# A change to a kernel

A Trainium2 kernel in raw Bass. Each change is traced through the code before it is run; then its result is given, and at the end why.

## The inputs

From the reference program:

~~~python
kernel_name = 'mk_prb_d2_jaxref_r8_49ae02'
~~~

The reference program's inputs, by name, type and shape:

~~~text
L0_attn_x: float32 [32, 256, 128]
L0_attn_W_qkv: float32 [128, 384]
L0_attn_b_qkv: float32 [384]
L0_attn_W_out: float32 [128, 128]
L0_attn_b_out: float32 [128]
L0_attn_rel_emb_k: float32 [129, 8]
L0_attn_rel_emb_v: float32 [129, 8]
L0_ffn_Wg: float32 [16, 128]
L0_ffn_We_gate: float32 [16, 64, 128]
L0_ffn_We_up: float32 [16, 64, 128]
L0_ffn_We_down: float32 [16, 128, 64]
L0_ffn_Ws_gate: float32 [256, 128]
L0_ffn_Ws_up: float32 [256, 128]
L0_ffn_Ws_down: float32 [128, 256]
L0_ffn_Wsg: float32 [1, 128]
L1_attn_q_w: float32 [128, 128]
L1_attn_k_w: float32 [128, 128]
L1_attn_v_w: float32 [128, 128]
L1_attn_o_w: float32 [128, 128]
L1_ffn_router_w: float32 [16, 128]
L1_ffn_router_b: float32 [16]
L1_ffn_w1: float32 [16, 128, 512]
L1_ffn_b1: float32 [16, 512]
L1_ffn_w2: float32 [16, 512, 128]
L1_ffn_b2: float32 [16, 128]
~~~

## The kernel

This version passes the check below. Parts that the changes do not touch are left out, as marked.

~~~python
import math
from contextlib import ExitStack
import numpy as np
import concourse.bass as bass
from concourse import mybir
from concourse.alu_op_type import AluOpType as ALU
F32 = mybir.dt.float32
BF16 = mybir.dt.bfloat16
F32R = mybir.dt.float32r
I32 = mybir.dt.int32
U32 = mybir.dt.uint32
ACT = mybir.ActivationFunctionType
AX = mybir.AxisListType
P = 128
S = 256
D = 128
# ... lines 17 to 23 left out
NK = E * HID // P + SH // P
# ... lines 25 to 37 left out
def program(nc, io, nb, cap):
    T = nb * S
    NT = T // P
    SLOTS = E * cap
    JT = cap // P
    ctx = ExitStack()
    with ctx:
# ... lines 45 to 48 left out
        packed = nc.dram_tensor("packed", (SLOTS + 2 * T, D), F32).ap()
# ... lines 50 to 58 left out
        cview, at = {}, 0
# ... lines 60 to 79 left out
        q_bias = sb("q_bias", [P, 4])
        with ExitStack() as pa:
# ... lines 82 to 94 left out
            M_ps = bank_a("ffn_front")
# ... lines 96 to 133 left out
            turned = sema("xnT_ready")
# ... lines 135 to 158 left out
            def _(sp):
# ... lines 160 to 177 left out
                for half in range(2):
                    sp.dma_start(rel_k[half * D // 2:(half + 1) * D // 2, :],
                                 bass.AP(tensor=ek.tensor, offset=0, ap=[[0, H // 2], [n, C], [1, n]])).then_inc(load_sem, 16)
                sp.wait_ge(ext_sem, 48)
                sp.dma_start(rel_v[:, :], bass.AP(tensor=rel_v_ext.tensor, offset=0, ap=[[C, P], [1, (S + P) * C]])).then_inc(load_sem, 16)
# ... lines 183 to 200 left out
            def _(pool):
                pool.wait_ge(load_sem, LOADS)
                for p in range(-1, NP):
                    for k in range(NK):
                        n = NK * p + k
                        if p >= 0:
# ... lines 207 to 209 left out
                            pool.tensor_tensor(hid[p % 2][:, k, :], hid[p % 2][:, k, :], gate_bc[m % 3][:, :], ALU.mult).then_inc(hid_done, 1)
                        if p + 1 < NP and k == 3:
                            pool.wait_ge(xn_done, p + 2)
                            here = residual[:, TP * (p + 1):TP * (p + 2), :]
                            pool.tensor_tensor(here, here, rview["bout"].unsqueeze(1).to_broadcast((P, TP, D)), ALU.add).then_inc(bout_added, 1)
# ... lines 215 to 222 left out
            def _(act):
                act.wait_ge(load_sem, LOADS)
                for p in range(-1, NP):
                    for k in range(NK):
                        n = NK * p + k
                        if p >= 0:
# ... lines 229 to 231 left out
                            act.activation(th[n % 2][:, :], G_ps[n % 2][:, :], ACT.Tanh, scale=0.5).then_inc(th_done, 1)
                            if k <= NCHUNK:
# ... lines 234 to 238 left out
                                act.copy(gate_bc[m % 3][:, :], B_ps[:, :]).then_inc(gate_moved, 1)
                        if p + 1 < NP:
                            new = (p + 1) % 2
                            if k == 4:
                                act.wait_ge(turned, p + 2)
# ... lines 244 to 246 left out
                                act.copy(xnT[new][:, :], M_ps[:, :]).then_inc(xnT_moved, 1)
# ... lines 248 to 250 left out
                                act.copy(xnT2[new][:, 0, :].bitcast(F32R), xnT[new][:, :]).then_inc(upper_done, 1)
                            if k == 8:
                                act.wait_ge(gap_done, p + 2)
                                act.activation(ex[:, :], gap[:, :], ACT.Exp)
                                act.activation(sg[:, :], logit[:, :, E], ACT.Tanh, scale=0.5).then_inc(ex_done, 1)
                            if k == 9:
                                act.wait_ge(gatesT_ready, p + 2)
                                act.copy(gatesT[new][:, :].bitcast(F32R), M_ps[0:2 * NG, :]).then_inc(gatesT_moved, 1)
            @block.vector
            def _(dve):
# ... lines 261 to 277 left out
                def newton():
                    link(dve.tensor_tensor(a, y, y, ALU.mult))
                    link(dve.scalar_tensor_tensor(c, a, -0.5, v, ALU.mult, ALU.mult))
                    link(dve.scalar_tensor_tensor(y, c, 1.5, y, ALU.add, ALU.mult))
                def normal_end(p):
                    if p >= 1:
                        dve.wait_ge(turned, p)
# ... lines 285 to 288 left out
                def top_two(p):
                    dve.wait_ge(routed, p + 1)
                    dve.tensor_copy(logit[:, :, :], M_ps[:, 0:TP * NG].rearrange("p (t e) -> p t e", e=NG)).then_inc(logits_moved, 1)
# ... lines 292 to 331 left out
                    dve.tensor_tensor(q_bias[:, :], cview["head_scale"], wview["bq"].to_broadcast((P, 4)), ALU.mult)
# ... lines 333 to 337 left out
                def add_ffn(p):
# ... lines 339 to 341 left out
                    dve.tensor_tensor(here, here, D_ps[p % 2][:, :].rearrange("p (t d) -> p t d", d=D), ALU.add).then_inc(added, 1)
                for p in range(-1, NP):
                    for k in range(NK):
                        n = NK * p + k
                        if p >= 0:
# ... lines 347 to 351 left out
                            dve.tensor_tensor(hid[p % 2][:, k, :], ga[n % 2][:, :], U_ps[n % 2][:, :], ALU.mult).then_inc(hid_raw, 1)
# ... lines 353 to 372 left out
            def _(pe):
                pe.wait_ge(load_sem, LOADS)
                def front(p, k):
                    if k == 4:
# ... lines 377 to 381 left out
                        ins.then_inc(turned, 1)
# ... lines 383 to 440 left out
        with ExitStack() as pm:
            def sm(name, shape, dt=F32):
                return pm.enter_context(nc.sbuf_tensor(name, shape, dt))
            def bank_m(name, n=1):
                return pm.enter_context(nc.psum_tensor(name, [P, 512 * n], F32))
            def semm(name):
                return pm.enter_context(nc.semaphore(name + "_m"))
            TP = 4
            UB = 8
            NU0 = UB * nb
            LEAD = 4
# ... lines 452 to 455 left out
            M_ps = bank_m("projected0")
            xt = [sm(f"xt0_{i}", [P, S]) for i in range(2)]
            q_of = [sm(f"q0_heads{i}", [P, 4, S]) for i in range(2)]
            k_of = [sm(f"k0_sides{i}", [P, 2, S]) for i in range(2)]
            v_of = [sm(f"v0_heads{i}", [P, KT, 4, D]) for i in range(2)]
            rel_s = [sm(f"rel_s{i}", [P, 4, 3 * R]) for i in range(2)]
            bias = [[sm(f"rel_bias{qt}_{i}", [P, 4, S]) for i in range(3)] for qt in range(2)]
            neg = [sm(f"neg_scores0_{i}", [P, 4, S]) for i in range(2)]
            low = [sm(f"low0_{i}", [P, 4]) for i in range(3)]
            probs = [sm(f"probs0_{i}", [P, 4, S]) for i in range(3)]
# ... lines 466 to 473 stand in the diff
            ctxT = sm("ctxT0", [P, S])
            z = sm("z0", [P, 2, 512])
            xn2 = [sm(f"xn2_{i}", [P, TP, D]) for i in range(2)]
            xn2T = sm("xn2T", [P, TP * P])
            stats = sm("stats1", [P, TP, 6])
            mv = sm("mv1", [P, TP, 2])
            nw = sm("nw1", [P, 4, TP])
# ... lines 481 to 502 left out
            scat = sm("scat", [P, TP, 2], U32)
            xt_in = [semm(f"xt_in{i}") for i in range(2)]
            zeros_set = semm("zeros_set")
            started = semm("counts_cleared")
            spare_full = semm("spare_full")
            spare_free = semm("spare_free")
            scored = semm("scores_ready")
            rel_moved = semm("relative_scores_moved")
            rel_written = [semm(f"relative_scores_written{i}") for i in range(2)]
            bias_in = [[semm(f"bias_in{qt}_{i}") for i in range(3)] for qt in range(2)]
            bias_zeroed = semm("bias_zeroed")
            lowest = semm("lowest_ready")
            exped = semm("probs_ready")
            turned = semm("probsT_ready")
            moved0 = semm("probsT_first_half_moved")
            moved1 = semm("probsT_second_half_moved")
            valued = semm("values_ready")
# ... lines 520 to 528 stand in the diff
            xn2T_stored = semm("xn2T_stored")
            gap_done = semm("gap_done")
            ex_done = semm("ex_done")
            chosen_done = semm("chosen_done")
            slots_done = semm("slots_done")
            rows_known = semm("rows_known")
            scattered = semm("scattered")
            BANDS = (((0, R, 3 * R, 0, 2 * R), (0, 0, 3 * R, 0, 3 * R)), ((3 * R, 0, 3 * R, R, 4 * R), (3 * R, 0, 2 * R, 2 * R, 4 * R)))
            def bias_of(u):
                return bias[u % UB // 4][u % 4 % 3]
            def bias_sem(u):
                return bias_in[u % UB // 4][u % 4 % 3]
            def bias_reads(u):
                qt, i = u % UB // 4, u % 4
                return sum(1 for v in range(u + 1) if v % UB // 4 == qt and v % 4 % 3 == i % 3)
            def bias_before(u):
                older = [v for v in range(max(0, u - UB - 4), u) if v % UB // 4 == u % UB // 4 and v % 4 % 3 == u % 4 % 3]
                return older[-1] if older else None
            job_list = [(-8, "q", 0), (-7, "k", 0), (-6, "v", 0)]
# ... lines 548 to 557 stand in the diff
                    job_list.append((s, "v", b + 1))
                if r == 7 and odd and 3 <= b < nb + 3:
                    job_list.append((s, "xn2T", (b - 3) // 2))
                if r == 4 and not odd and 4 <= b < nb + 4:
                    job_list.append((s, "router1", (b - 4) // 2))
                if r == 7 and not odd and 4 <= b < nb + 4:
                    job_list.append((s, "prefix", (b - 4) // 2))
                if r == 5 and 1 <= b <= nb:
                    job_list.append((s, "turn_a", b - 1))
                if r == 6 and 1 <= b <= nb:
                    job_list.append((s, "turn_b", b - 1))
            job_no = {}
            for _, name, b in job_list:
                job_no[name, b] = 1 + sum(1 for other, _ in job_no if other != "turn_a")
            jobs_at = {}
            for s, name, b in job_list:
                jobs_at.setdefault(s, []).append((name, b))
# ... lines 575 to 577 left out
            def _(sp):
                sp.dma_start(xt[0][:, :], xnT0[0]).then_inc(xt_in[0], 16)
                sp.dma_start(xt[1][:, :], xnT0[1]).then_inc(xt_in[1], 16)
                def write_relative(u):
                    where = rel_rows[u % UB]
                    sp.wait_ge(rel_moved, u + 1)
# ... lines 584 to 589 left out
                def read_bias(u):
# ... lines 591 to 594 left out
                    if bias_before(u) is not None:
                        sp.wait_ge(lowest, 4 * (bias_before(u) + 1))
# ... lines 597 to 601 left out
                def store_xn2T(p):
                    sp.wait_ge(spare_free, job_no["xn2T", p])
                    sp.dma_start(xnT1[2 * p:2 * p + 2].rearrange("b p s -> p b s"),
                                 xn2T[:, :].rearrange("p (b s) -> p b s", b=2)).then_inc(xn2T_stored, 16)
                for u in range(NU0):
# ... lines 607 to 609 left out
                    b, r = divmod(u, UB)
                    if r == 6 and b + 2 < nb:
                        sp.wait_ge(spare_full, job_no["v", b])
# ... lines 613 to 615 left out
                read_bias(NU0 - 1)
# ... lines 617 to 620 left out
            def _(pool):
                for qt in range(2):
                    for i in range(3):
                        pool.memset(bias[qt][i][:, :, :], 0.0).then_inc(bias_zeroed, 1)
                for i in range(2):
                    pool.memset(v_of[i][:, :, :, :], 0.0).then_inc(zeros_set, 1)
                def rows_of(p):
                    pool.wait_ge(slots_done, p + 1)
                    if p >= 1:
                        pool.wait_ge(scattered, 128 * p)
                    pool.tensor_tensor(scat_f[:, :, :], dumpk[:, :, :], sk[:, :, :], ALU.add).then_inc(rows_known, 1)
# ... lines 632 to 665 stand in the diff
                            ins = act.activation(k_of[b % 2][:, i, :], M_ps[:, 0:S], ACT.Identity, bias=key_bias[:, i:i + 1])
                        ins.then_inc(spare_free, 1)
                    if name == "xn2T":
                        act.wait_ge(spare_full, job_no[name, b])
# ... lines 670 to 677 stand in the diff
                            act.wait_ge(valued, u - 7)
# ... lines 679 to 691 stand in the diff
                    for name, b in jobs_at.get(s - 1, ()):
                        move(name, b)
                        if name == "router1":
                            act.wait_ge(gap_done, b + 1)
                            act.activation(ex[:, :], gap[:, :], ACT.Exp).then_inc(ex_done, 1)
            @block.vector
            def _(dve):
# ... lines 699 to 708 left out
                def normal_begin():
# ... lines 710 to 712 left out
                    link(dve.tensor_scalar(v, mv[:, :, 1], EPS, None, ALU.add))
                    link(dve.tensor_scalar(a.bitcast(I32), v.bitcast(I32), 1, None, ALU.logical_shift_right))
                    link(dve.tensor_scalar(y.bitcast(I32), a.bitcast(I32), -1.0, float(MAGIC), ALU.mult, ALU.add))
                def newton():
                    link(dve.tensor_tensor(a, y, y, ALU.mult))
                    link(dve.scalar_tensor_tensor(c, a, -0.5, v, ALU.mult, ALU.mult))
                    link(dve.scalar_tensor_tensor(y, c, 1.5, y, ALU.add, ALU.mult))
                def normal_end(p):
                    if p >= 2:
                        dve.wait_ge(scattered, 128 * (p - 1))
# ... lines 723 to 726 left out
                def top_two(p):
                    n = job_no["router1", p]
                    dve.wait_ge(spare_full, n)
                    dve.tensor_tensor(logit[:, :, :], M_ps[:, 0:TP * E].rearrange("p (t e) -> p t e", e=E),
                                      rview["brouter1"].unsqueeze(1).to_broadcast((P, TP, E)), ALU.add).then_inc(spare_free, 1)
                    dve.wait_ge(spare_free, n)
# ... lines 733 to 744 left out
                    dve.tensor_tensor(chosen[:, :, :], oh[:, :, 0, :], oh[:, :, 1, :], ALU.add).then_inc(chosen_done, 1)
                def top_softmax(p):
# ... lines 747 to 749 left out
                    link(dve.tensor_tensor(gk[:, :, 1], gk[:, :, 0], ex[:, :], ALU.mult))
                def slots(p):
                    n = job_no["prefix", p]
                    dve.wait_ge(spare_full, n)
                    dve.tensor_copy(before[:, :, :], M_ps[:, 0:(TP + 1) * E].rearrange("p (t e) -> p t e", e=E)).then_inc(spare_free, 1)
                    dve.wait_ge(spare_free, n)
                    link(dve.tensor_tensor(pos[:, :, :], before[:, 0:TP, :], counts[:, :].unsqueeze(1).to_broadcast((P, TP, E)), ALU.add))
                    dve.tensor_tensor(counts[:, :], counts[:, :], before[:, TP, :], ALU.add)
                    link(dve.tensor_tensor(posk[:, :, :, :], oh[:, :, :, :], pos[:, :, :].unsqueeze(2).to_broadcast((P, TP, 2, E)), ALU.mult))
                    link(dve.tensor_reduce(pk[:, :, :], posk[:, :, :, :], AX.X, ALU.add))
                    link(dve.tensor_scalar(kept[:, :, :], pk[:, :, :], float(cap), None, ALU.is_lt))
                    link(dve.scalar_tensor_tensor(slot[:, :, :], idx[:, :, :], float(cap), pk[:, :, :], ALU.mult, ALU.add))
                    if p >= 1:
                        dve.wait_ge(rows_known, 2 * p)
                    link(dve.tensor_tensor(sk[:, :, :], slot[:, :, :], kept[:, :, :], ALU.mult))
                    dve.tensor_copy(slot_ids[:, TP * p:TP * (p + 1), :], sk[:, :, :])
                    link(dve.tensor_tensor(dumpk[:, :, :], dump_at[:, :, :], kept[:, :, :], ALU.mult))
                    link(dve.tensor_tensor(dumpk[:, :, :], dump_at[:, :, :], dumpk[:, :, :], ALU.subtract))
                    dve.tensor_scalar(dump_at[:, :, :], dump_at[:, :, :], float(TP * P), None, ALU.add).then_inc(slots_done, 1)
                def slot_weights(p):
                    link(dve.tensor_tensor(gk2[:, :, :], gk[:, :, :], kept[:, :, :], ALU.mult))
                    link(dve.tensor_tensor(den[:, :], gk2[:, :, 0], gk2[:, :, 1], ALU.add))
                    link(dve.tensor_scalar(den[:, :], den[:, :], 1e-9, None, ALU.add))
                    link(dve.reciprocal(den[:, :], den[:, :]))
                    link(dve.tensor_tensor(slot_w[:, TP * p:TP * (p + 1), :], gk2[:, :, :],
                                           den[:, :].unsqueeze(2).to_broadcast((P, TP, 2)), ALU.mult))
                dve.tensor_copy(dump_at[:, :, :], cview["dump"].rearrange("p (i k) -> p i k", k=2))
                dve.memset(counts[:, :], 0.0).then_inc(started, 1)
# ... lines 778 to 784 stand in the diff
                        for j in range(4):
                            dve.tensor_tensor_reduce(neg[s % 2][:, j, :], S_ps[:, 512 * j:512 * j + S], bias_of(s)[:, j, :],
# ... lines 787 to 801 stand in the diff
                        if g >= 2:
                            dve.wait_ge(spare_full, job_no["turn_b", g // 2 - 1])
                        dve.tensor_tensor(z[:, g % 2, :].rearrange("p (a q) -> p a q", q=4),
                                          RV_ps[:, :].rearrange("p (a q) -> p a q", q=4),
                                          cview["mask_rel"].unsqueeze(1).to_broadcast((P, P, 4)), ALU.mult).then_inc(rel_masked, 1)
                    b, r = divmod(s, UB)
                    if 1 <= b <= nb:
                        if r == 1:
# ... lines 810 to 816 stand in the diff
                            dve.tensor_copy(rinv_c[:, :, :, :].rearrange("p t h c -> p (t h) c"),
                                            rinv[:, :, :].rearrange("p t h -> p (t h)").unsqueeze(2).to_broadcast((P, 2 * H, C))
                                            ).then_inc(inverted, 1)
                    for name, b in jobs_at.get(s - 1, ()):
                        if name == "v":
                            dve.wait_ge(spare_full, job_no[name, b])
                            if b < 2:
# ... lines 824 to 826 left out
                            for kt in range(KT):
                                to = v_of[b % 2][:, kt, :, :]
                                ins = dve.tensor_tensor(bass.AP(tensor=to.tensor, offset=to.offset, ap=[to.ap[0], [D + C, 4], [32, 4], [1, C]]),
                                                        M_ps[:, kt * D:(kt + 1) * D].rearrange("p (j i c) -> p i j c", i=4, c=C),
                                                        rview["bv"].rearrange("p (j i c) -> p i j c", i=4, c=C), ALU.add)
                            ins.then_inc(spare_free, 1)
                        if name == "turn_b":
                            n = job_no[name, b]
                            dve.wait_ge(spare_full, n)
                            dve.wait_ge(ctx_moved, b + 1)
                            link(dve.tensor_tensor(ctx_all[:, :], M_ps[:, 0:S], ctx_s[:, :], ALU.add))
                            dve.tensor_tensor(ctxT[:, :], ctx_all[:, :], M_ps[:, S:2 * S], ALU.mult).then_inc(spare_free, 1)
                        if name == "out":
                            n = job_no[name, b]
                            here = residual[:, 2 * b:2 * b + 2, :]
                            dve.wait_ge(spare_full, n)
                            dve.tensor_tensor(here, here, M_ps[:, 0:S].rearrange("p (a d) -> p a d", a=2), ALU.add).then_inc(spare_free, 1)
                            dve.wait_ge(spare_free, n)
                        if name == "router1":
                            top_two(b)
                        if name == "prefix":
                            slots(b)
# ... lines 849 to 864 stand in the diff
                        top_softmax(p)
                    p = (b - 5) // 2
                    if b >= 5 and b % 2 == 1 and p < nb // 2 and r == 1:
                        slot_weights(p)
                dve.wait_ge(chain, links[0])
            @block.tensor
            def _(pe):
                def project(name, b):
                    n = job_no[name, b]
                    if n > 1 and name != "turn_b":
                        pe.wait_ge(spare_free, n - 1)
                    if name == "q":
                        pe.wait_ge(xt_in[b % 2], 16 * (b // 2 + 1))
                        ins = pe.matmul(M_ps[:, 0:S], wview["wqkv"][:, 0:D], xt[b % 2][:, :], start=True, stop=True)
                    if name == "k":
                        ins = pe.matmul(M_ps[:, 0:S], wview["wqkv"][:, D:2 * D], xt[b % 2][:, :], start=True, stop=True)
                    if name == "v":
                        for i in range(KT):
                            ins = pe.matmul(M_ps[:, i * D:(i + 1) * D], xt[b % 2][:, i * P:(i + 1) * P], wview["wqkv"][:, 2 * D:3 * D],
                                            start=True, stop=True)
                    if name in ("turn_a", "turn_b"):
                        pe.wait_ge(rel_masked, 2 * b + 2)
                        if name == "turn_a":
                            pe.wait_ge(inverted, b + 1)
                            for qt in range(2):
                                pe.matmul(M_ps[:, S + qt * P:S + (qt + 1) * P], rinv_c[:, qt, :, :].rearrange("p h c -> p (h c)"), ident,
# ... lines 891 to 900 left out
                    if name == "out":
                        pe.wait_ge(spare_free, job_no["turn_b", b])
                        for i in range(2):
                            ins = pe.matmul(M_ps[:, i * D:(i + 1) * D], ctxT[:, i * P:(i + 1) * P], wview["wout"], start=True, stop=True)
                    if name == "xn2T":
                        pe.wait_ge(xn2_done, b + 1)
                        for i in range(TP):
                            ins = pe.transpose(M_ps[:, i * P:(i + 1) * P], xn2[b % 2][:, i, :], ident)
                    if name == "router1":
                        pe.wait_ge(spare_free, job_no["xn2T", b])
                        for i in range(TP):
                            ins = pe.matmul(M_ps[:, i * E:(i + 1) * E], xn2T[:, i * P:(i + 1) * P], wview["wrouter1"], start=True, stop=True)
                    if name == "prefix":
                        pe.wait_ge(chosen_done, b + 1)
                        earlier, every = tri[:, 0:P], tri[:, P:2 * P]
                        for i in range(TP + 1):
                            o = M_ps[:, i * E:(i + 1) * E]
                            for k in range(i):
                                ins = pe.matmul(o, every, chosen[:, k, :], start=(k == 0), stop=(i == TP and k == TP - 1))
                            if i < TP:
                                ins = pe.matmul(o, earlier, chosen[:, i, :], start=(i == 0), stop=True)
                    if name != "turn_a":
                        ins.then_inc(spare_full, 1)
                def score(u):
                    b, i, qt = u // UB, u % 4, u % UB // 4
                    if u % UB == 0:
# ... lines 927 to 944 stand in the diff
                        if u >= 1:
                            pe.wait_ge(moved1, u)
                    else:
                        pe.wait_ge(moved0, u + 1)
                    for j in range(4):
                        ins = pe.transpose(PT_ps[:, j * P:(j + 1) * P], probs[u % 3][:, j, kt * P:(kt + 1) * P], ident)
                    ins.then_inc(turned, 1)
                def value(u):
                    b, i, qt = u // UB, u % 4, u % UB // 4
                    pe.wait_ge(moved1, u + 1)
                    if u % UB == 0:
                        pe.wait_ge(spare_free, job_no["v", b])
# ... lines 957 to 965 left out
                def relative_value(g, part):
                    qt = g % 2
                    if part == 0:
                        pe.wait_ge(moved1, 4 * g + 4)
                        if g >= 1:
                            pe.wait_ge(rel_masked, g)
                    for G in (2 * part, 2 * part + 1):
                        for kt in range(KT):
                            for t in range(4):
                                q0 = 16 * G + 4 * t
                                y0 = P * kt - P * qt - q0 + S - 4
                                ins = pe.matmul(RV_ps[32 * t:32 * t + 32, 64 * G:64 * G + 64], rel_v[:, C * y0:C * y0 + 32],
                                                probsT[:, qt, :, kt, :, q0:q0 + 4], start=(kt == 0), stop=(kt == KT - 1),
                                                skip_group_check=True)
                    if part == 3:
                        ins.then_inc(rel_valued, 1)
                for s in STEPS:
                    if 0 <= s - 1 < NU0:
# ... lines 984 to 1004 stand in the diff
        v_of = [sb(f"v1_heads{i}", [P, KT, 4, D]) for i in range(2)]
        one_of = sb("ones_heads", [P, 4, 32])
        zeros_set = sem("zeros_set")
        ones_set = sem("ones_set")
        alibi_built = sem("alibi_built")
        with ExitStack() as pc:
# ... lines 1011 to 1033 left out
            with nc.Block() as block:
# ... lines 1035 to 1044 left out
                def _(sp):
                    sp.dma_start(b2[:, :, :].rearrange("p e d -> p (e d)"), io["b2"].partition_broadcast(P)).then_inc(b2_in, 16)
                    def body(e, i, first):
                        if not first:
                            sp.wait_ge(down, (e - 1) * NQ)
                        sp.dma_start(xe[i][:, :, :], packed_t[bass.ds(e, 1)].rearrange("a p j d -> p (a j) d")).then_inc(loaded[i], 16)
                        sp.dma_start(w1[i][:, :], io["w1"][bass.ds(e, 1)].rearrange("a p f -> p (a f)")).then_inc(loaded[i], 16)
                        sp.dma_start(w2[i][:, :, :], io["w2"][bass.ds(e, 1)].rearrange("a (m p) d -> p (a m) d", p=P)).then_inc(loaded[i], 16)
# ... lines 1053 to 1082 left out
                def _(act):
                    def body(e, i, first):
                        for q, (j0, n) in enumerate(QT):
                            for f in range(FT):
# ... lines 1087 to 1089 left out
                                act.activation(he[:, f, j0 * P:(j0 + n) * P], U_ps[f][:, 0:n * P], ACT.Gelu,
                                               bias=b1e[i][:, f:f + 1]).then_inc(gelu, 1)
                    b1v = wview["b1"].rearrange("p (e f) -> p e f", f=FT)
                    def with_bias(e, i, first):
                        act.copy(b1e[i][:, :], b1v[:, bass.ds(e, 1), :].rearrange("p a f -> p (a f)")).then_inc(b1_moved, 1)
# ... lines 1095 to 1098 left out
                def _(dve):
                    dve.wait_ge(b2_in, 16)
                    def body(e, i, first):
# ... lines 1102 to 1106 left out
                        for q, (j0, n) in enumerate(QT):
# ... lines 1108 to 1110 left out
                            dve.tensor_tensor(ye[i][:, j0:j0 + n, :], Y_ps[(i * NQ + q) % 2][:, 0:n * D].rearrange("p (j d) -> p j d", d=D),
                                              b2[:, bass.ds(e, 1), :].to_broadcast((P, n, D)), ALU.add).then_inc(y_moved, 1)
                    experts(dve, body)
                @block.gpsimd
                def _(pool):
                    def body(e, i, first):
                        pool.wait_ge(y_moved, (e + 1) * NQ)
                        pool.dma_start(out_t[bass.ds(e, 1)].rearrange("a p j d -> p (a j) d"), ye[i][:, :, :]).then_inc(stored[i], 16)
# ... lines 1119 to 1124 left out
                    for h in range(H):
                        pool.tensor_scalar(alibi[:, h, :], cview["distance"], float(SLOPES[h]), None, ALU.mult).then_inc(alibi_built, 1)
# ... lines 1127 to 1129 left out
        with ExitStack() as pb:
# ... lines 1131 to 1139 left out
            M_ps = bank_b("projected1")
            xt = [sbb(f"xt1_{i}", [P, S]) for i in range(2)]
            q_of = [sbb(f"q1_heads{i}", [P, 4, S]) for i in range(2)]
            kT = [sbb(f"kT1_{i}", [P, S]) for i in range(2)]
            neg = [sbb(f"neg_scores1_{i}", [P, 4, S]) for i in range(3)]
            low = [sbb(f"low1_{i}", [P, 4]) for i in range(3)]
            probs = [sbb(f"probs1_{i}", [P, 4, S]) for i in range(3)]
# ... lines 1147 to 1157 left out
            scored = semb("scores_ready")
            lowest = semb("lowest_ready")
            exped = semb("probs_ready")
            turned = semb("probsT_ready")
# ... lines 1162 to 1164 left out
            inverted = semb("inverse_sums_ready")
            normed = semb("context_ready")
            spare_full = semb("spare_full")
            spare_free = semb("spare_free")
# ... lines 1169 to 1171 left out
            UB = 8
# ... lines 1173 to 1179 left out
            job_list = [(-2, "qk", 0), (-1, "v", 0)]
# ... lines 1181 to 1185 left out
            job_no = {(name, b): n + 1 for n, (_, name, b) in enumerate(job_list)}
# ... lines 1187 to 1191 left out
            def store(sp, b):
                sp.wait_ge(spare_free, job_no["out", b])
# ... lines 1194 to 1196 left out
            def _(sp):
                for b in range(nb):
                    if b >= 2:
                        sp.wait_ge(spare_full, job_no["v", b - 2])
# ... lines 1201 to 1208 left out
            def _(pool):
                def gather(b):
                    for i in range(2):
                        for k in range(2):
                            pool.indirect_dma_start(out=expert_rows[b % 2][:, i, k, :], out_offset=None, in_=expert_out,
                                                    in_offset=bass.IndirectOffsetOnAxis(ap=slot_ids[:, 2 * b + i, k:k + 1], axis=0)
                                                    ).then_inc(gathered[b % 2], 16)
                gather(0)
                for b in range(nb):
# ... lines 1218 to 1224 left out
                    pool.tensor_tensor(weighted[:, :, :, :], expert_rows[b % 2][:, :, :, :],
                                       slot_w[:, 2 * b:2 * b + 2, :].unsqueeze(3).to_broadcast((P, 2, 2, D)),
                                       ALU.mult).then_inc(rows_weighted, 1)
                    pool.wait_ge(rows_weighted, b + 1)
                    pool.tensor_tensor(with_one[:, :, :], weighted[:, :, 0, :], residual[:, 2 * b:2 * b + 2, :],
                                       ALU.add).then_inc(one_added, 1)
                    pool.wait_ge(one_added, b + 1)
                    if b >= 2:
                        pool.wait_ge(spare_free, job_no["out", b - 2])
                    pool.tensor_tensor(with_two[b % 2][:, :, :], with_one[:, :, :], weighted[:, :, 1, :],
                                       ALU.add).then_inc(both_added, 1)
            @block.scalar
            def _(act):
                def move(name, b):
                    n = job_no[name, b]
                    if name == "qk":
# ... lines 1241 to 1243 left out
                        act.copy(kT[b % 2][:, :], M_ps[:, S:2 * S]).then_inc(spare_free, 1)
                    elif name == "v":
# ... lines 1246 to 1254 left out
                        ins.then_inc(spare_free, 1)
                for s in STEPS:
                    if 0 <= s < NU1:
                        w = width(s)
                        if s >= 3:
                            act.wait_ge(turned, s - 2 + wide_before(s - 2))
                        for j in range(4):
                            act.wait_ge(lowest, 4 * s + j + 1)
                            act.activation(probs[s % 3][:, j, 0:w], neg[s % 3][:, j, 0:w], ACT.Exp,
                                           bias=low[s % 3][:, j:j + 1], scale=-1.0).then_inc(exped, 1)
                    u = s - 1
                    if 0 <= u < NU1 and half_of(u) == 1:
                        act.wait_ge(turned, u + 1 + wide_before(u + 1))
                        if u >= 3:
                            act.wait_ge(valued, u - 2)
                        act.copy(probsT[u % 3][:, 1, :, :].rearrange("p g q -> p (g q)"), PT_ps[1][:, :]).then_inc(moved1, 1)
# ... lines 1271 to 1273 left out
            def _(dve):
                for s in STEPS:
                    if s >= 6 and s % 4 == 2 and s // 4 - 1 < 2 * nb:
                        g = s // 4 - 1
                        dve.wait_ge(valued, 4 * (g + 1))
                        dve.reciprocal(rinv[g % 2][:, :], O_ps[:, P:2 * P]).then_inc(inverted, 1)
                        dve.wait_ge(inverted, g + 1)
                        if g >= 4:
                            dve.wait_ge(spare_full, job_no["out", g // 2 - 2])
                        dve.tensor_tensor(ctxT[g // 2 % 2][:, g % 2 * P:(g % 2 + 1) * P], O_ps[:, 0:P], rinv[g % 2][:, :],
                                          ALU.mult).then_inc(normed, 1)
                    if 0 <= s < NU1:
                        w, i = width(s), s % 4
                        dve.wait_ge(scored, s + 1)
                        if s == 0:
                            dve.wait_ge(alibi_built, H)
                        if s >= 3:
                            dve.wait_ge(exped, 4 * (s - 2))
                        for j in range(4):
                            dve.tensor_tensor_reduce(neg[s % 3][:, j, 0:w], S_ps[j][:, 0:w],
                                                     alibi[:, 4 * j + i, S - w:S], 1.0, 3e38, ALU.add, ALU.min,
                                                     low[s % 3][:, j:j + 1]).then_inc(lowest, 1)
                    u = s - 1
                    if 0 <= u < NU1:
                        dve.wait_ge(turned, u + 1 + wide_before(u))
# ... lines 1299 to 1301 left out
                    for name, b in jobs_at.get(s - 1, ()):
                        if name == "out":
                            dve.wait_ge(spare_full, job_no[name, b])
# ... lines 1305 to 1307 left out
                            dve.tensor_tensor(total[b % 2][:, :, :], M_ps[:, 0:S].rearrange("p (a d) -> p a d", a=2),
                                              with_two[b % 2][:, :, :], ALU.add).then_inc(spare_free, 1)
            @block.tensor
            def _(pe):
                def project(name, b):
                    n = job_no[name, b]
                    if n > 1:
                        pe.wait_ge(spare_free, n - 1)
# ... lines 1316 to 1329 left out
                def score(u):
                    b, w, i, q0 = u // UB, width(u), u % 4, half_of(u) * P
                    if u % UB == 0:
                        pe.wait_ge(spare_free, job_no["qk", b])
                    if u >= 1:
                        pe.wait_ge(lowest, 4 * u)
                    for j in range(4):
                        rows = slice(32 * j, 32 * j + 32)
                        ins = pe.matmul(S_ps[j][:, 0:w], q_of[b % 2][rows, i, q0:q0 + P],
                                        kT[b % 2][rows, 0:w], start=True, stop=True)
                    ins.then_inc(scored, 1)
                def turn(u):
                    pe.wait_ge(exped, 4 * (u + 1))
                    for kt in range(half_of(u) + 1):
# ... lines 1344 to 1349 left out
                        ins.then_inc(turned, 1)
                def value(u):
# ... lines 1352 to 1359 left out
                    if u % UB == 0:
                        pe.wait_ge(spare_free, job_no["v", b])
# ... lines 1362 to 1381 left out
def shape_constants(nb, cap):
    T = nb * S
# ... lines 1384 to 1407 left out
def kernel(**inputs):
# ... lines 1409 to 1411 left out
    nb = a["L0_attn_x"].shape[0]
    T = nb * S
    cap = capacity(T)
    wqkv, bqkv = a["L0_attn_W_qkv"], a["L0_attn_b_qkv"]
    w = {
        "wqkv": wqkv,
        "wout": a["L0_attn_W_out"],
        "wdown": np.concatenate([a["L0_ffn_We_down"].transpose(0, 2, 1).reshape(E * HID, D), a["L0_ffn_Ws_down"].T],
                                axis=0).reshape(NK, P, D).transpose(1, 0, 2).reshape(P, NK * D),
# ... lines 1421 to 1445 left out
~~~

## The check

Each version is built for the chip and then run in the instruction-level simulator with its race detector on. The run must end, and the outputs must be finite and agree with the reference within bounds. A version can fail by a data race, a semaphore race, a deadlock, NaN or inf, wrong values, a read of memory that it has not written, or a refusal by the build. The simulator fills memory that was never written with NaN and refuses most reads of bytes that still belong to an earlier tile. The race detector takes semaphore waits and drains, with what follows from them, as order. Queue order serves between TensorE's matmuls and transposes, except in the row-tile case below; on another engine it does not order a compute instruction's write after an earlier compute instruction's read, whatever the distance. It also counts as data races, when nothing orders them, two engines on one PSUM bank and 32-partition quadrant, reads included; two matmuls from different row tiles of one tiling mode into one bank and quadrant; and two Pool instructions in which different Q7 cores both read or both write the same 16 partitions, the cores being counted from each operand's start partition. A wait on an engine's compute instruction covers its earlier compute instructions. Most reads of SBUF or PSUM bytes last written under another tensor's name are refused, padding included.

## Change 1, to the kernel above

~~~diff
--- before.py
+++ after.py
@@ -466,8 +466,7 @@
             probsT = sm("probsT0_s", [P, 2, 4, KT, 4, P])
             ctx_s = sm("ctx_s", [P, S])
             sums = [sm(f"sums0_{i}", [P, 2, 4, 4]) for i in range(2)]
-            half1 = [sm(f"half1_{i}", [P, 4, P]) for i in range(2)]
-            half2 = [sm(f"half2_{i}", [P, 4, P // 2]) for i in range(2)]
+            q_raw = sm("q0_raw", [P, S])
             rinv = sm("rinv0", [P, 2, H])
             rinv_c = sm("rinv0_c", [P, 2, H, C])
             ctx_all = sm("ctx_all", [P, S])
@@ -520,9 +519,8 @@
             rel_valued = semm("relative_values_ready")
             rel_masked = semm("relative_values_masked")
             ctx_moved = semm("context_moved")
-            halved = semm("probs_halved")
-            summed = semm("probs_quartered")
-            reduced = semm("sums_ready")
+            rel_scored = semm("relative_scores_ready")
+            q_ready = semm("query_heads_ready")
             inverted = semm("inverse_sums_ready")
             chain = semm("dve_chain")
             xn2_done = semm("xn2_done")
@@ -548,10 +546,10 @@
             for s in range(0, UB * (nb + 4)):
                 b, r = divmod(s, UB)
                 odd = b % 2 == 1
-                if r == 0 and 2 <= b < nb + 2:
+                if r == 0 and b + 1 < nb:
+                    job_list.append((s, "q", b + 1))
+                if r == 1 and 2 <= b < nb + 2:
                     job_list.append((s, "out", b - 2))
-                if r == 1 and b + 1 < nb:
-                    job_list.append((s, "q", b + 1))
                 if r == 2 and b + 1 < nb:
                     job_list.append((s, "k", b + 1))
                 if r == 3 and b + 1 < nb:
@@ -632,34 +630,34 @@
                     pool.wait_ge(rows_known, 2 * p + 1)
                     pool.tensor_copy(scat[:, :, :], scat_f[:, :, :]).then_inc(rows_known, 1)
                     pool.wait_ge(rows_known, 2 * p + 2)
-                for u in range(NU0 + 5 * UB):
-                    if u < NU0:
-                        pool.wait_ge(exped, 4 * (u + 1))
-                        if u >= 2:
-                            pool.wait_ge(summed, u - 1)
-                        pool.tensor_tensor(half1[u % 2][:, :, :], probs[u % 3][:, :, 0:P], probs[u % 3][:, :, P:S], ALU.add).then_inc(halved, 1)
-                        pool.wait_ge(halved, u + 1)
-                        if u >= 2:
-                            pool.wait_ge(reduced, u - 1)
-                        pool.tensor_tensor(half2[u % 2][:, :, :], half1[u % 2][:, :, 0:P // 2], half1[u % 2][:, :, P // 2:P], ALU.add).then_inc(summed, 1)
-                    p, place = divmod(u - 5 * UB - 1, 2 * UB)
-                    if 0 <= p < nb // 2:
-                        if place == 0:
-                            rows_of(p)
-                        if place < 2 * TP:
-                            pool.indirect_dma_start(
-                                out=packed, out_offset=bass.IndirectOffsetOnAxis(ap=scat[:, place // 2, place % 2:place % 2 + 1], axis=0),
-                                in_=xn2[p % 2][:, place // 2, :], in_offset=None).then_inc(scattered, 16)
+                def query_heads(b):
+                    pool.wait_ge(spare_free, job_no["q", b])
+                    for i in range(4):
+                        ins = pool.tensor_scalar(q_of[b % 2][:, i, :], q_raw[:, :], cview["head_scale"][:, i:i + 1], q_bias[:, i:i + 1],
+                                                 ALU.mult, ALU.add)
+                    ins.then_inc(q_ready, 1)
+                query_heads(0)
+                for b in range(nb + 5):
+                    if b + 1 < nb:
+                        query_heads(b + 1)
+                    p, odd = divmod(b - 5, 2)
+                    if odd == 0 and 0 <= p < nb // 2:
+                        rows_of(p)
+                        for i in range(TP):
+                            for k in range(2):
+                                pool.wait_ge(lowest, 4 * min(NU0, UB * b + 2 * i + k))
+                                pool.indirect_dma_start(
+                                    out=packed, out_offset=bass.IndirectOffsetOnAxis(ap=scat[:, i, k:k + 1], axis=0),
+                                    in_=xn2[p % 2][:, i, :], in_offset=None).then_inc(scattered, 16)
                 pool.wait_ge(scattered, 128 * (nb // 2))
             @block.scalar
             def _(act):
                 def move(name, b):
                     if name == "q":
                         act.wait_ge(spare_full, job_no[name, b])
-                        for i in range(4):
-                            ins = act.activation(q_of[b % 2][:, i, :], M_ps[:, 0:S], ACT.Identity,
-                                                 bias=q_bias[:, i:i + 1], scale=cview["head_scale"][:, i:i + 1])
-                        ins.then_inc(spare_free, 1)
+                        if b >= 1:
+                            act.wait_ge(q_ready, b)
+                        act.copy(q_raw[:, :], M_ps[:, 0:S]).then_inc(spare_free, 1)
                     if name == "k":
                         act.wait_ge(spare_full, job_no[name, b])
                         for i in range(2):
@@ -670,8 +668,19 @@
                         if b >= 1:
                             act.wait_ge(xn2T_stored, 16 * b)
                         act.copy(xn2T[:, :], M_ps[:, :]).then_inc(spare_free, 1)
+                def exps(s, j):
+                    act.wait_ge(lowest, 4 * s + j + 1)
+                    act.activation(probs[s % 3][:, j, :], neg[s % 2][:, j, :], ACT.Exp, bias=low[s % 3][:, j:j + 1], scale=-1.0,
+                                   accum_out=sums[s // UB % 2][:, s % UB // 4, j, s % 4:s % 4 + 1]).then_inc(exped, 1)
                 for s in STEPS:
                     u = s - 1
+                    if 0 <= s < NU0:
+                        if s >= 3:
+                            act.wait_ge(turned, 2 * (s - 3) + 2)
+                        if s % UB == 0 and s >= 2 * UB:
+                            act.wait_ge(inverted, s // UB - 1)
+                        exps(s, 0)
+                        exps(s, 1)
                     if 0 <= u < NU0:
                         act.wait_ge(turned, 2 * u + 1)
                         if u >= 8:
@@ -679,13 +688,8 @@
                             act.wait_ge(rel_valued, (u - 8) // 4 + 1)
                         act.copy(probsT[:, u % UB // 4, u % 4, 0, :, :].rearrange("p j q -> p (j q)"), PT_ps[:, :]).then_inc(moved0, 1)
                     if 0 <= s < NU0:
-                        if s >= 3:
-                            act.wait_ge(turned, 2 * (s - 3) + 2)
-                            act.wait_ge(halved, s - 2)
-                        for j in range(4):
-                            act.wait_ge(lowest, 4 * s + j + 1)
-                            act.activation(probs[s % 3][:, j, :], neg[s % 2][:, j, :], ACT.Exp,
-                                           bias=low[s % 3][:, j:j + 1], scale=-1.0).then_inc(exped, 1)
+                        exps(s, 2)
+                        exps(s, 3)
                     if 0 <= u < NU0:
                         act.wait_ge(turned, 2 * u + 2)
                         act.copy(probsT[:, u % UB // 4, u % 4, 1, :, :].rearrange("p j q -> p (j q)"), PT_ps[:, :]).then_inc(moved1, 1)
@@ -778,7 +782,7 @@
                 dve.wait_ge(started, 1)
                 for s in STEPS:
                     if 0 <= s < NU0:
-                        dve.wait_ge(scored, s + LEAD)
+                        dve.wait_ge(scored, s + 1)
                         dve.wait_ge(bias_sem(s), 32 * bias_reads(s))
                         if s >= 2:
                             dve.wait_ge(exped, 4 * (s - 1))
@@ -787,15 +791,11 @@
                                                      1.0, 3e38, ALU.add, ALU.min, low[s % 3][:, j:j + 1]).then_inc(lowest, 1)
                     u = s + LEAD - 1
                     if 0 <= u < NU0:
-                        dve.wait_ge(scored, u + 1)
+                        dve.wait_ge(rel_scored, u + 1)
                         if u >= 2:
                             dve.wait_ge(rel_written[u % 2], 32 * (u // 2))
                         dve.tensor_copy(rel_s[u % 2][:, :, :],
                                         S_ps[:, :].rearrange("p (j w) -> p j w", j=4)[:, :, S:S + 3 * R]).then_inc(rel_moved, 1)
-                    u = s - 2
-                    if 0 <= u < NU0:
-                        dve.wait_ge(summed, u + 1)
-                        dve.tensor_reduce(sums[u // UB % 2][:, u % UB // 4, :, u % 4], half2[u % 2][:, :, :], AX.X, ALU.add).then_inc(reduced, 1)
                     if s >= 8 and s % 4 == 0 and s // 4 - 2 < 2 * nb:
                         g = s // 4 - 2
                         dve.wait_ge(rel_valued, g + 1)
@@ -810,7 +810,7 @@
                             dve.wait_ge(valued, UB * b)
                             dve.tensor_copy(ctx_s[:, :], O_ps[:, 0:S]).then_inc(ctx_moved, 1)
                         if r == 3:
-                            dve.wait_ge(reduced, UB * b)
+                            dve.wait_ge(exped, 4 * UB * b)
                             link(dve.reciprocal(rinv[:, :, :], sums[(b - 1) % 2][:, :, :, :].rearrange("p t j i -> p t (j i)")))
                             if b >= 2:
                                 dve.wait_ge(spare_full, job_no["turn_b", b - 2])
@@ -849,16 +849,15 @@
                     b, r = divmod(s, UB)
                     p = (b - 3) // 2
                     if b >= 3 and b % 2 == 1 and p < nb // 2:
-                        if r == 1:
+                        if r == 2:
                             normal_stats(p)
-                        if r == 2:
+                        if r == 3:
                             normal_begin()
-                        if r == 3:
-                            newton()
-                        if r == 4:
+                        if r == 5:
                             newton()
                             newton()
-                        if r == 5:
+                        if r == 6:
+                            newton()
                             normal_end(p)
                     p = (b - 4) // 2
                     if b >= 4 and b % 2 == 0 and p < nb // 2 and r == 7:
@@ -927,18 +926,22 @@
                         pe.wait_ge(spare_free, job_no["k", b])
                     for j in range(4):
                         rows = slice(32 * j, 32 * j + 32)
+                        if u >= 1:
+                            pe.wait_ge(lowest, 4 * (u - 1) + j + 1)
                         ins = pe.matmul(S_ps[:, 512 * j:512 * j + S], q_of[b % 2][rows, i, qt * P:(qt + 1) * P],
                                         k_of[b % 2][rows, qt, :], start=True, stop=True)
-                    return ins
+                    ins.then_inc(scored, 1)
                 def relative(u):
                     b, i, qt = u // UB, u % 4, u % UB // 4
                     if u % UB == 0:
-                        pe.wait_ge(spare_free, job_no["q", b])
+                        pe.wait_ge(q_ready, b + 1)
+                    if u >= 1:
+                        pe.wait_ge(rel_moved, u)
                     for j in range(4):
                         rows = slice(32 * j, 32 * j + 32)
                         ins = pe.matmul(S_ps[:, 512 * j + S:512 * j + S + 3 * R], q_of[b % 2][rows, i, qt * P:(qt + 1) * P],
                                         rel_tab[rows, qt, :], start=True, stop=True)
-                    return ins
+                    ins.then_inc(rel_scored, 1)
                 def turn(u, kt):
                     if kt == 0:
                         pe.wait_ge(exped, 4 * (u + 1))
@@ -984,21 +987,14 @@
                         turn(s - 1, 0)
                     if 0 <= s - 2 < NU0:
                         value(s - 2)
+                    if 0 <= s - 5 < NU0:
+                        relative_value((s - 5) // 4, (s - 5) % 4)
                     if 0 <= s - 1 < NU0:
                         turn(s - 1, 1)
-                    if 0 <= s - 5 < NU0:
-                        relative_value((s - 5) // 4, (s - 5) % 4)
-                    u, ur = s + 1, s + LEAD
-                    if 0 <= ur < NU0 + LEAD - 1:
-                        if 0 <= u - 1:
-                            pe.wait_ge(lowest, 4 * u)
-                        if ur >= 1:
-                            pe.wait_ge(rel_moved, min(ur, NU0))
-                        if 0 <= u:
-                            ins = score(u)
-                        if ur < NU0:
-                            ins = relative(ur)
-                        ins.then_inc(scored, 1)
+                    if 0 <= s + 1 < NU0:
+                        score(s + 1)
+                    if 0 <= s + LEAD < NU0:
+                        relative(s + LEAD)
                     for name, b in jobs_at.get(s, ()):
                         project(name, b)
         alibi = sb("alibi", [P, H, S])
~~~

### Trace

1. Hunks in order.
- H1: `half1`, `half2` removed; `q_raw` [P, S] added.
- H2: `halved`, `summed`, `reduced` removed; `rel_scored`, `q_ready` added.
- H3: job "q" moves to r == 0, "out" to r == 1 (`job_no`, `M_ps`).
- H4: Pool's halving loop removed; `query_heads` writes `q_of` from `q_raw`; scatters now wait on `lowest`; ScalarE copies `M_ps` to `q_raw` after `q_ready`.
- H5, H6: `exps` with `accum_out` into `sums`, split around the first `probsT` copy; a wait on `inverted` added, the wait on `halved` removed.
- H7, H8: DVE waits `scored >= s + 1` and `rel_scored >= u + 1`; the reduce into `sums` removed.
- H9: the reciprocal waits `exped >= 4 * UB * b`.
- H10: normalisation steps move to r = 2, 3, 5, 6.
- H11: `score` waits on `lowest` per j; `relative` waits on `q_ready` and `rel_moved`; each has its own semaphore (`S_ps`).
- H12: the joint wait block on TensorE is replaced by separate `score(s + 1)` and `relative(s + LEAD)`; `relative_value` moves before `turn(s - 1, 1)`.

2. Layout of `S_ps`. Slices start at `512 * j`, and the Trainium skill, PSUM — Partial Sum Buffer, gives a bank as 512 fp32 values. Bank j therefore holds the scores in columns 0 to 255 and the relative scores in columns 256 to 256 + 3R. The matmul outputs `S_ps[:, ...]` and the DVE reads both span all 128 partitions, so every quadrant is touched. The same page states that two engines on one bank and quadrant collide even at disjoint columns, and the check counts this as a race. Four accesses meet in each bank:
- TensorE `score`, a write.
- TensorE `relative`, a write.
- DVE `tensor_tensor_reduce`, a read of bank j.
- DVE `tensor_copy(rel_s...)`, a read of all four banks.

3. The waits that leave with H12. The old step s waited `lowest >= 4 * (s + 1)` and `rel_moved >= s + 4` before either matmul group. That covered the reduces of s and the copy of s + 3. One `scored` increment followed both groups, and the DVE waited for it before either read. The two engines thus took turns on the whole of `S_ps`. In the new code each writer waits only for the reader of its own columns.

4. Does `score(u)` collide with the copy into `rel_s`? DVE step s issues the reduces of s first, then the copy of s + 3.
- First trips: TensorE runs `relative(0)` at s = -4 and so on to `relative(2)` at s = -2. At s = -1 it runs `score(0)` with no `lowest` wait, since u = 0. The last `rel_moved` wait before it was in `relative(2)`, `rel_moved >= 2`, covering copies 0 and 1.
- Copy 2 is issued at DVE step -1 after `rel_scored >= 3`, and increments `rel_moved` to 3. TensorE waits for 3 only inside `relative(3)`, which comes after `score(0)`.
- The other wait in `score(0)` is `spare_free >= job_no["k", 0]` = 2, raised by ScalarE's moves at steps -7 and -6, long before copy 2.
- So `score(0)` writes banks 0 to 3 while copy 2 may read them, and no wait orders the two either way.
- Middle trip, s = 1: `score(2)` waits `lowest >= 4 + j + 1`, the reduce j of unit 1. Copy 4 follows those reduces on the DVE and waits only `rel_scored >= 5`, met at TensorE step 0. The write to bank 3 is released by the last reduce, exactly when copy 4 becomes the next DVE instruction.
- Last such trip: `score(NU0 - 3)` against copy NU0 - 1.
The suspicion holds on every trip. The definition of `STEPS` is left out; the middle trips do not depend on it.

5. Does `relative(u)` collide with the reduces? At TensorE step 0, `score(1)` raises `scored` to 2, then `relative(4)` waits `rel_moved >= 4` (copy 3, DVE step 0) and writes the four banks. DVE step 1 needs only `scored >= 2`, where it formerly needed 5, so its reduces of unit 1 read the same banks unordered with `relative(4)`. This is a second bank conflict, one per step.

6. `q_raw` and `q_of`.
- ScalarE writes all of `q_raw` and raises `spare_free`; Pool waits `spare_free >= job_no["q", b]` before its first read.
- The next overwrite waits `q_ready >= b`, raised after `query_heads(b - 1)`.
- Operands are SBUF with two fp32 pointer scalars starting at partition 0, so each Q7 core stays on its own partitions and PSUM is not touched by Pool.
- Overwrite of `q_of[b % 2]` for batch b + 1: the "q" job is at step 8b on TensorE, after `score(8b + 1)`. The last reader of batch b - 1 was `score(8b - 1)` at step 8b - 2. `spare_full` covers it, and the chain through ScalarE's `spare_free` reaches Pool.
- `score(8b)` follows `relative(8b)`, which waited `q_ready >= b + 1` three steps earlier. Closed by that wait.

7. Is there a cycle? The first scatter trip is Pool b = 5.
- It issues `query_heads(6)` (job at step 40), then `rows_of(0)`, which needs "prefix" at step 39 and `slots` at DVE step 40.
- It then waits `lowest` up to 4 × 47 = 188, the reduce of unit 46, which needs `score(46)` at TensorE step 45.
- `relative(48)` at step 44 needs `q_ready >= 7`, already raised by `query_heads(6)`.
- `query_heads(7)` is needed only at step 52.
- In ScalarE step s, `exps(s, 0)` now precedes the `moved0` copy; it needs `score(s)` from TensorE step s - 1, which needs no move of step s.
No cycle appears in these lines.

8. `sums`. `exps` writes entry [qt, j, i] for 2 × 4 × 4 entries per batch. The reciprocal for batch b - 1 waits `exped >= 32b`, all of them. At s = 16 the overwrite of `sums[0]` waits `inverted >= 1`, raised by the copy that follows batch 0's reciprocal at DVE step 11. Whether the accumulator starts afresh in each instruction the Trainium skill does not say; any error there would show only in the values at the end.

9. H3 and H10.
- "out" for b - 2 still follows "turn_b" of b - 2 at step 8(b - 1) + 6. The DVE adds it at r = 2 in the jobs loop, ending with `dve.wait_ge(spare_free, n)`, before `normal_stats` at r = 2.
- Three `newton()` calls remain.
- `normal_end` at r = 6 precedes "xn2T" at r = 7.
- With `halved` gone, TensorE is the only printed reader of `probs`, and `turned >= 2 * (s - 3) + 2` covers it.
- `relative_value` part 0 for g runs at s = 4g + 5 and waits `moved1 >= 4g + 4`, raised at ScalarE step 4g + 4 after `turn(4g + 3, 1)`; the move creates no forward wait.

10. Weighing. Steps 4 and 5 give unordered TensorE writes and DVE reads on the same `S_ps` banks and quadrants. They recur on every step of the attention loop, from `score(0)` onward. No printed line gives grounds for a refusal by the build, and a fault in values would surface later. The forecast is a data race, a PSUM bank conflict on `S_ps`.

Verdict before the run: it fails with a data race (chance of passing: 4 in 100).

### Result

The version failed with a data race.

~~~text
PsumBankConflict: PSUM bank conflict (core 0): DVE READ(scores0) and the earlier PE WRITE(scores0) both use PSUM bank 0, partitions 0-31, and nothing orders them: the earlier instruction is PE instruction #1953 and engine DVE is only synchronized with PE instructions through #1952.
Prior Instruction I-18432 :  PE Matmult wait:S[spare_free_m]>=2 out=[dt.float32@scores0_set:[[2048, 128], [1, 256]]] in=[dt.float32@k0_sides0_set:[[512, 32], [1, 256]], dt.float32@q0_heads0_set:[[1024, 32], [1, 128]]] start_tensor_calc=True stop_tensor_calc=True tile_size=(32, 128) tile_position=(0, 0) 
Current Instruction I-13482 : DVE TensorCopy wait:S[relative_scores_written0_m]>=32 out=[dt.float32@rel_s0_set:[[768, 128], [1, 768]]] in=[dt.float32@scores0_set+256:[[2048, 128], [512, 4], [1, 192]]]  update:S[relative_scores_moved_m]++1
~~~

## Trying a fix

Step 4 found it: `scores0` is `S_ps`, PE #1953 is `score(0)` after `spare_free` >= 2, and the DVE wait of 32 marks copy 2. Step 5's conflict is the same slip. Both engines need turns on whole banks, supplied by cross-waits on `rel_moved` and `rel_scored`.

~~~diff
--- before.py
+++ after.py
@@ -784,4 +784,5 @@
                     if 0 <= s < NU0:
                         dve.wait_ge(scored, s + 1)
+                        dve.wait_ge(rel_scored, min(s + LEAD, NU0))
                         dve.wait_ge(bias_sem(s), 32 * bias_reads(s))
                         if s >= 2:
@@ -925,4 +926,5 @@
                     if u % UB == 0:
                         pe.wait_ge(spare_free, job_no["k", b])
+                    pe.wait_ge(rel_moved, min(u + LEAD - 1, NU0))
                     for j in range(4):
                         rows = slice(32 * j, 32 * j + 32)
~~~

`score(u)` now follows copy u + 2, and the reduces of s follow `relative(s + 3)`, so TensorE and DVE alternate. In the tail, `NU0` caps both counts and the per-bank `lowest` waits suffice. The new cycle risk is Pool: at b its scatters need `relative(8b + 9)`, hence `q_ready >= b + 2`, which `query_heads(b + 1)` raised before them. Remaining doubts are `accum_out` and left-out lines; a pass is likelier. Chance of passing: 77 in 100.

The patched version passed the check.

The run confirms that the patched version is free of the reported bank conflict, in the simulator only, since it was not run on a chip. The patch cures the fault: both engines again take turns. It gives up part of the overlap that the split semaphores allowed; until the tail, the per-bank `lowest` waits in `score` are redundant. The DVE wait, aimed at step 5's conflict, was not tested alone.

## Why change 1 failed

The rule is in the Trainium skill, PSUM — Partial Sum Buffer: two engines must not use one bank and quadrant at once, even at disjoint columns. Before the change, `pe.wait_ge(rel_moved, min(ur, NU0))` stood before both matmul groups, and `dve.wait_ge(scored, s + LEAD)` held the reduces behind both.

If the accesses overlap on a chip, that page reports `PSUM_COLLISION`, status 1004, and wrong read data.

The trace in hindsight. Step 4 decided it, and its middle and last trips and step 5 follow from the same missing order. Five phrases are false, and none changes the finding:
- Step 2, "columns 256 to 256 + 3R": the last of these columns is 255 + 3R.
- Step 4, copy 4 "waits only `rel_scored >= 5`": it also waits `rel_written[0] >= 64`.
- Step 5, "needs only `scored >= 2`": DVE step 1 also waits on `bias_sem(1)`.
- Step 6, "`q_of[b % 2]` for batch b + 1": that batch's buffer is `q_of[(b + 1) % 2]`, the one batch b - 1 used.
- Step 10, "on every step of the attention loop": the last unordered pair is at TensorE step NU0 - 4, `score(NU0 - 3)` against copy NU0 - 1.

The first trips in step 4 rested on the left-out `STEPS`, and the message confirms them. Step 7 assumed `nb` above 7, since `query_heads(7)` exists only then. The patched version keeps `q_raw`, `accum_out` and the moved jobs, and its pass bears out the conclusions of steps 6 to 9 for the simulator, the accumulator doubt included.

To carry over. When one semaphore guarding a PSUM tensor is split into one per column range, check which ranges share a bank and quadrant. Accesses to it by two different engines, reads and writes alike, must be ordered, not only a write and the reader of its own columns.
